# A change to a kernel

A Trainium2 kernel in raw Bass. Each change is traced through the code before it is run; then its result is given, and at the end why.

## The inputs

The reference program's inputs, by name, type and shape:

~~~text
x: float32 [1250, 1024]
src: int32 [40000]
dst: int32 [40000]
L0_gnn_rms_w: float32 [1024]
L0_gnn_W_down: float32 [1024, 256]
L0_gnn_Wl: float32 [256, 256]
L0_gnn_Wr: float32 [256, 256]
L0_gnn_att: float32 [4, 64]
L0_gnn_W_up: float32 [256, 1024]
L0_mix_Wq: float32 [1024, 1024]
L0_mix_bq: float32 [1024]
L0_mix_Wk: float32 [1024, 1024]
L0_mix_bk: float32 [1024]
L0_mix_Wv: float32 [1024, 1024]
L0_mix_bv: float32 [1024]
L0_mix_Wo: float32 [1024, 1024]
L0_mix_bo: float32 [1024]
L0_ffn_gate_w: float32 [512, 1024]
L0_ffn_up_w: float32 [512, 1024]
L0_ffn_down_w: float32 [1024, 512]
L0_ffn_s_in: float32 [1]
L0_ffn_s_in_down: float32 [1]
~~~

## The kernel

This version passes the check below. Parts that the changes do not touch are left out, as marked.

~~~python
import math
from contextlib import ExitStack
import concourse.bass as bass
from concourse import mybir
ALU = mybir.AluOpType
ACT = mybir.ActivationFunctionType
AX = mybir.AxisListType
F32 = mybir.dt.float32
BF16 = mybir.dt.bfloat16
I32 = mybir.dt.int32
U8 = mybir.dt.uint8
P = 128
N = 1250
E = 40000
D = 1024
HID = 256
H = 4
DH = HID // H
MR = DH + 1
HR = DH + 2
SLOPE = 0.2
ROW = H * HR
I = 512
C = 10
NC = N // C
KB = D // P
R = 6
RPC = 9
SLOTS = R * RPC
LAST = C * RPC - 1
PAD = 64
DG_HI, DG_LO = 40, 32
TC = E // NC
PIECES = 4
TP = TC // PIECES
NEG = -1.0e30
LN_EPS = 1e-5
RMS_EPS = 1e-6
FP4_MAX, FP8_MAX = 6.0, 448.0
QB = 16
SCALE = (D // 16) ** -0.5
EXPONENT = 0x7F800000
TIE_UP = 1.0 + 2.0 ** -22
HALF = 512
NH2 = N // 5
GRAM_AT, GROUP_US = 115.0, {"gram": 9.0, "p0": 4.0, "base": 7.7}
FIRST_ROUND_US, ROUND_US = 206.0, 8.6
GRAM = ([(m, 1) for m in range(4)] + [(m, 0) for m in range(4)] + [(m, 1) for m in range(4, 8)]
        + [(m, 0) for m in range(4, 8)])
def product_groups():
    g = []
    for n in range(5):
        g += [("hid", 2 * n, "act"), ("hid", 2 * n + 1, "act")]
    g += [("lr", c, "act") for c in range(C)] + [("lin", 0, "act")]
    for kind, eng in (("gram", "act"), ("p", "dve"), ("kv", "dve"), ("t1", "act"), ("t2", "act")):
        if kind == "p":
            g.append(("p0", 0, "dve"))
        g += [(kind, i, eng) for i in range(16)]
    g += [("bias", 0, "dve"), ("bias", 1, "dve")] + [("base", i, "act") for i in range(2 * C)]
    return g
def gps_layer(nc, x, src, dst, rms_w, w_down, wl, wr, att, w_up, wq, bq, wk_t, bk, wv_t, bv,
# ... lines 62 to 69 left out
    with ExitStack() as ctx:
        def sb(name, shape, dt=F32):
            return ctx.enter_context(nc.sbuf_tensor(name, shape, dt))
        def ps(name, shape, dt=F32):
            return ctx.enter_context(nc.psum_tensor(name, shape, dt))
        def sem(name):
            return ctx.enter_context(nc.semaphore(name))
        msg_table = nc.dram_tensor("msg_table", (N, ROW), F32, kind="Internal").ap()
        src_table = nc.dram_tensor("src_table", (1, E + PAD), I32, kind="Internal").ap()
        csr_dram = nc.dram_tensor("csr_dram", (2, DG_HI * DG_LO), F32, kind="Internal").ap()
        gu_dram = nc.dram_tensor("gu_dram", (P, KB, D), BF16, kind="Internal").ap()
        dn_dram = nc.dram_tensor("dn_dram", (P, 4, D), BF16, kind="Internal").ap()
# ... lines 82 to 94 left out
        round_mem = sb("round_mem", [P, 4 * (R + 1) * ROW + SLOTS * H + R * HID])
        xg = [round_mem[0:NC, i * (R + 1) * ROW:(i + 1) * (R + 1) * ROW].rearrange("p (j f) -> p j f", j=R + 1)
              for i in range(4)]
        m0 = 4 * (R + 1) * ROW
# ... lines 99 to 102 left out
        prod_mem = round_mem[:, 7872:]
        acc_sb = sb("acc_sb", [NC, C, ROW])
        z = sb("z", [NC, 3, R + 1, H])
        pz = sb("pz", [NC, 2, R + 1, H])
        idx = sb("idx", [NC, C, SLOTS], I32)
        unused = sb("unused", [NC, C, SLOTS], U8)
# ... lines 109 to 117 left out
        stats = sb("stats", [NC, 2, 6])
        rstd = sb("rstd", [NC, C])
        rrms = sb("rrms", [NC, C])
        small = sb("small", [NC, C])
        less_mean = sb("less_mean", [NC, C])
        minus_half = sb("minus_half", [NC, C])
        colsum = sb("colsum", [P, KB])
        p0_sb = sb("p0_sb", [P, KB])
# ... lines 126 to 153 left out
        tail_x_in = [sem("tail_x_in0"), sem("tail_x_in1")]
        wt_out = [sem("wt_out0"), sem("wt_out1")]
        stored = sem("stored")
        neigh_in = sem("neigh_in")
        xg_in = [sem(f"xg_in{i}") for i in range(4)]
        pool_const = sem("pool_const")
        pool_step = sem("pool_step")
        dve_step = sem("dve_step")
        act_step = sem("act_step")
        stats_done = sem("stats_done")
        rstd_done = sem("rstd_done")
        xhat_done = sem("xhat_done")
        wd_scaled, watt_done = sem("wd_scaled"), sem("watt_done")
        xt_tp, xt_taken = sem("xt_tp"), sem("xt_taken")
        digits_done, hist_read = sem("digits_done"), sem("hist_read")
        tot_done, off_done, csr_done = sem("tot_done"), sem("off_done"), sem("csr_done")
        flag_in, flag_all = sem("flag_in"), sem("flag_all")
        order_done, over_done = sem("order_done"), sem("over_done")
        sort_const, sort_count, sort_sum, sort_row, sort_part, sort_place, sort_src, sort_pick, sort_put, sorted_src = (
            sem(f"sort_{k}") for k in ("const", "count", "sum", "row", "part", "place", "src", "pick", "put", "done"))
        sort_dve, over_tick = sem("sort_dve"), sem("over_tick")
        over_edge, over_near, over_idx, over_xg, over_z, over_e, over_dve = (
            sem(f"over_{k}") for k in ("edge", "near", "idx", "xg", "z", "e", "dve"))
        start_done, idx_done = sem("start_done"), sem("idx_done")
        acc_full = sem("acc_full")
        acc_taken = {"act": sem("acc_taken_act"), "dve": sem("acc_taken_dve")}
        w_quantized = sem("w_quantized")
        wmax_done, gmax_done = sem("wmax_done"), sem("gmax_done")
        w_scaled, w_spread, w_rounded = sem("w_scaled"), sem("w_spread"), sem("w_rounded")
        q_scaled, q_spread, q_rounded = sem("q_scaled"), sem("q_spread"), sem("q_rounded")
        h_scaled, h_spread, h_rounded = sem("h_scaled"), sem("h_spread"), sem("h_rounded")
        wq_done, wq_tp, wq_taken = sem("wq_done"), sem("wq_tp"), sem("wq_taken")
        colsum_done = sem("colsum_done")
        lin_done = sem("lin_done")
        z_done, e_done, mul_done, sum_done = sem("z_done"), sem("e_done"), sem("mul_done"), sem("sum_done")
        acc_zeroed = sem("acc_zeroed")
        gnn_norm = sem("gnn_norm")
        gt_tp, gt_taken = sem("gt_tp"), sem("gt_taken")
        base_done = sem("base_done")
        ln2_done = sem("ln2_done")
        x2_full, x2_done = sem("x2_full"), sem("x2_done")
        stats2_done, rstd2_done = sem("stats2_done"), sem("rstd2_done")
        q_done, q_tp, q_taken = sem("q_done"), sem("q_tp"), sem("q_taken")
        gu_full, silu_done, hid_done = sem("gu_full"), sem("silu_done"), sem("hid_done")
        h_done, h_tp, h_taken = sem("h_done"), sem("h_tp"), sem("h_taken")
        down_full, y_done = sem("down_full"), sem("y_done")
        base = xhat
        ones_row = wslot[0][0:1, 2560:2560 + P]
        bias_row = wslot[0][0:1, 2560 + P:2560 + P + D]
        wup_sb = big_a[:, 0:2 * D].rearrange("p (k d) -> p k d", k=2)
        x_tile = [big_a[0:NC, (2 + i) * D:(3 + i) * D] for i in range(2)]
        ln2 = [big_a[0:NC, (4 + i) * D:(5 + i) * D] for i in range(2)]
        qa = big_a[0:NC, 6 * D:7 * D]
        silu = [big_a[0:NC, 7 * D + i * I:7 * D + (i + 1) * I] for i in range(2)]
        tail_mem = xhat_t[:, :, :].rearrange("p k n -> p (k n)")
        hidden = tail_mem[0:NC, 0:I]
        q_bf = [tail_mem[0:NC, (1 + i) * I:(2 + i) * I].bitcast(BF16) for i in range(2)]
        q_t = [tail_mem[:, (3 + i) * I:(4 + i) * I].bitcast(BF16).rearrange("p (k n) -> p k n", k=KB) for i in range(2)]
        h_bf = [tail_mem[0:NC, 5 * I + i * 256:5 * I + (i + 1) * 256].bitcast(BF16) for i in range(2)]
        h_t = [tail_mem[:, 6 * I + i * 256:6 * I + (i + 1) * 256].bitcast(BF16).rearrange("p (k n) -> p k n", k=4)
               for i in range(2)]
        gnn_tr = tail_mem[:, 7 * I:7 * I + 2 * N].rearrange("p (k n) -> p k n", k=2)
        tail_qs = tail_mem[0:NC, 7 * I + 2 * N:7 * I + 2 * N + 9 * 64].rearrange("p (a b) -> p a b", a=9)
        q_factors = [(tail_qs[:, 2 * i], tail_qs[:, 2 * i + 1]) for i in range(2)]
        h_factors = [(tail_qs[:, 4, 32 * i:32 * (i + 1)], tail_qs[:, 5, 32 * i:32 * (i + 1)]) for i in range(2)]
        gnn_out = [xr_sb[:, c, 0:HID] for c in range(C)]
        wgu_sb = wslot[1][:, :].bitcast(BF16).rearrange("p (k d) -> p k d", k=KB)
# ... lines 221 to 250 left out
        before = m_mem[0:NC, 1600:1600 + NC]
# ... lines 252 to 278 left out
        def view(n, d=HALF):
            return wslot[n % 2][:, :].rearrange("p (k d) -> p k d", d=d)
        block = ctx.enter_context(nc.Block())
        def turned_after(i):
            return [4 + i] if i < 4 else [3 + i] if 5 <= i <= 8 else []
        @block.sync
        def _(sp):
# ... lines 286 to 293 left out
            sp.dma_start(wlr_sb[:, :, HID:2 * HID], wr.rearrange("(k p) d -> p k d", p=P)).then_inc(gnn_w_in, 16)
            with nc.allow_non_contiguous_dma(reason="columns of small vectors"):
                for v, to in ((rms_w, rms_col), (bv, bv_col), (bq, bq_col)):
                    sp.dma_start(to[:], v.rearrange("(k p) -> p k", p=P)).then_inc(consts_in, 16)
            sp.dma_start(att_sb[:, :, 0:DH], att.unsqueeze(0).to_broadcast([P, H, DH])).then_inc(consts_in, 16)
            sp.dma_start(s_in_bc[:, 0:1], s_in.rearrange("(a b) -> a b", a=1).to_broadcast([P, 1])).then_inc(consts_in, 16)
            sp.dma_start(s_in_bc[:, 1:2], s_in_down.rearrange("(a b) -> a b", a=1).to_broadcast([P, 1])).then_inc(consts_in, 16)
            sp.dma_start(view(0, D), uses[0][1]).then_inc(w_in[0], 16)
            sp.wait_ge(hist_read, PIECES)
            sp.dma_start(view(1, D), uses[1][1]).then_inc(w_in[1], 16)
            for q in range(12):
# ... lines 305 to 312 left out
                if q == 4:
                    sp.wait_ge(acc_taken["act"], taken[index_of["lin", 0]])
                    sp.dma_start(msg_table.rearrange("(c p) f -> p c f", p=NC), acc_sb[:]).then_inc(table_out, 16)
                    sp.wait_ge(w_quantized, 1)
                    sp.dma_start(view(2), uses[2][1]).then_inc(w_in[0], 16)
# ... lines 318 to 330 left out
            sp.wait_ge(acc_full, index_of["gram", 15] + 1)
            sp.dma_start(bv_bc, bv.rearrange("(a d) -> a d", a=1).to_broadcast([P, D])).then_inc(vb_in, 16)
            sp.dma_start(bk_bc, bk.rearrange("(a d) -> a d", a=1).to_broadcast([P, D])).then_inc(vb_in, 16)
            for n in range(5, 11):
                sp.wait_ge(acc_full, read_by[n - 2])
# ... lines 336 to 353 left out
        def _(pool):
            steps = [0]
            def step(ins):
                steps[0] += 1
                ins.then_inc(pool_step, 1)
                pool.wait_ge(pool_step, steps[0])
            def by_block(to, factor, n):
                nb = n // QB
                v = to.rearrange("p (b i) -> p b i", i=QB)
                return nc.gpsimd.tensor_tensor(v, v, factor.unsqueeze(2).to_broadcast([to.shape[0], nb, QB]), ALU.mult)
            def enter_piece(q):
                pool.wait_ge(w_scaled, q + 1)
                by_block(wslot[(q // 4) % 2][:, (q % 4) * D:(q % 4 + 1) * D], w_factors[q % 2][1], D).then_inc(w_spread, 1)
            def leave_piece(q):
                pool.wait_ge(w_rounded, q + 1)
                by_block(wq_bf[q % 2], w_factors[q % 2][0], D).then_inc(wq_done, 1)
            def largest_weight(n):
                pool.wait_ge(wmax_done, n + 1)
                nc.gpsimd.partition_all_reduce(gmax[:, n:n + 1], wmax[:], P, bass.bass_isa.ReduceOp.max).then_inc(gmax_done, 1)
# ... lines 373 to 380 left out
            nc.gpsimd.iota(node_i, pattern=[[NC, C]], base=0, channel_multiplier=1).then_inc(pool_const, 1)
            nc.gpsimd.memset(minus_half[:], -0.5).then_inc(pool_const, 1)
            nc.gpsimd.memset(ones32, 1.0).then_inc(pool_const, 1)
            nc.gpsimd.memset(acc_sb[:], 1.0).then_inc(pool_const, 1)
            nc.gpsimd.memset(tick[:], 1.0).then_inc(over_tick, 1)
            pool.wait_ge(over_tick, 1)
# ... lines 387 to 390 left out
            pool.wait_ge(stats_done, 1)
            nc.gpsimd.tensor_tensor(rstd[:], small[:], minus_half[:], ALU.pow).then_inc(rstd_done, 1)
            pool.wait_ge(consts_in, 96)
            pool.wait_ge(gnn_w_in, 48)
            nc.gpsimd.tensor_tensor(wd_sb, wd_sb, rms_col[:].unsqueeze(2).to_broadcast([P, KB, HID]),
                                    ALU.mult).then_inc(wd_scaled, 1)
            pool.wait_ge(stats_done, 2)
            nc.gpsimd.tensor_tensor(rrms[:], small[:], minus_half[:], ALU.pow).then_inc(rstd_done, 1)
            pool.wait_ge(flag_in, 1)
            nc.gpsimd.partition_all_reduce(flags_all[:, 0:1], flags[:, 0:1], P, bass.bass_isa.ReduceOp.max).then_inc(flag_all, 1)
# ... lines 401 to 411 left out
            with pool.If(unordered > 0):
# ... lines 413 to 419 left out
                pool.wait_ge(sort_count, 2)
                pool.dma_start(is_node, csr_dram[0, 0:N].unsqueeze(0).to_broadcast([NC, N])).then_inc(sort_row, 16)
                pool.wait_ge(sort_place, 1)
                pool.wait_ge(sort_src, 16)
# ... lines 424 to 442 left out
            pool.wait_ge(table_out, 16)
            rounds_over = pool.value_load(flags_i[0:1, 1:2], min_val=0, max_val=E)
            with pool.If(rounds_over > 0):
                pool.wait_ge(wq_tp, 12)
                with pool.Fori(0, rounds_over) as r:
                    for c in range(C):
                        pool.wait_ge(over_tick, r * (2 * C) + (2 * c + 1))
                        pool.wait_ge(over_edge, r * C + (c + 1))
                        nc.gpsimd.tensor_tensor(tick[:, 1:2], tick[:, 1:2], tick[:, 1:2], ALU.mult).then_inc(over_tick, 1)
                        pool.indirect_dma_start(near_i, None, src_table, bass.IndirectOffsetOnAxis(edge_i, 1)).then_inc(over_near, 16)
                        pool.wait_ge(over_tick, r * (2 * C) + (2 * c + 2))
                        pool.wait_ge(over_idx, r * C + (c + 1))
                        nc.gpsimd.tensor_tensor(tick[:, 1:2], tick[:, 1:2], tick[:, 1:2], ALU.mult).then_inc(over_tick, 1)
                        for j in range(R):
                            pool.indirect_dma_start(xg[0][:, j, :], None, msg_table,
                                                    bass.IndirectOffsetOnAxis(idx_over[:, j:j + 1], 0)).then_inc(over_xg, 16)
                pool.wait_ge(over_done, 1)
            def add_x(c):
                if c < C:
                    if c == 0:
                        pool.wait_ge(acc_taken["act"], count["act"])
                    pool.wait_ge(tail_x_in[c % 2], 16 * (c // 2 + 1))
                    nc.gpsimd.tensor_tensor(base[:, c, :], base[:, c, :], x_tile[c % 2], ALU.add).then_inc(base_done, 1)
            def complete(g):
                c, r = divmod(g, RPC)
                if r == 0:
                    if g >= 1:
                        pool.wait_ge(lin_done, g)
                    step(nc.gpsimd.tensor_scalar(beside, unused[:, c, :].unsqueeze(2).to_broadcast([NC, SLOTS, H]), NEG, None, ALU.mult))
                    step(nc.gpsimd.tensor_tensor(beside, beside, xr_sb[:, c, DH:H * MR:MR].unsqueeze(1).to_broadcast([NC, SLOTS, H]), ALU.add))
                pool.wait_ge(xg_in[g % 4], 16 * R * (g // 4 + 1))
                lin = xg[g % 4][:, 0:R, DH:ROW:HR]
                nc.gpsimd.tensor_tensor(lin, lin, beside[:, r * R:(r + 1) * R, :], ALU.add).then_inc(lin_done, 1)
            for g in range(C * RPC):
                c, r = divmod(g, RPC)
                if g == LAST - 1:
                    add_x(0)
                if g == 1:
                    pool.wait_ge(wq_tp, 12)
                if g >= 4:
                    pool.wait_ge(sum_done, g - 3)
                for j in range(R):
                    pool.indirect_dma_start(xg[g % 4][:, j, :], None, msg_table,
                                            bass.IndirectOffsetOnAxis(idx[:, c, r * R + j:r * R + j + 1], 0)).then_inc(xg_in[g % 4], 16)
                if g >= 1:
                    complete(g - 1)
            complete(LAST)
            add_x(1)
            for k in range(-1, C + 1):
                c = k + 1
                if c < C:
                    pool.wait_ge(stats2_done, c + 1)
                    step(nc.gpsimd.tensor_tensor(rstd[:, c:c + 1], small[:, c:c + 1], minus_half[:, 0:1], ALU.pow))
                    nc.gpsimd.tensor_tensor(less_mean[:, c:c + 1], less_mean[:, c:c + 1], rstd[:, c:c + 1],
                                            ALU.mult).then_inc(rstd2_done, 1)
                if 0 <= k - 1 < C:
                    pool.wait_ge(h_scaled, k)
                    by_block(hidden, h_factors[(k - 1) % 2][1], I).then_inc(h_spread, 1)
                if c < C:
                    pool.wait_ge(q_scaled, c + 1)
                    by_block(ln2[c % 2], q_factors[c % 2][1], D).then_inc(q_spread, 1)
                if 0 <= k - 1 < C:
                    pool.wait_ge(h_rounded, k)
                    by_block(h_bf[(k - 1) % 2], h_factors[(k - 1) % 2][0], I).then_inc(h_done, 1)
                add_x(k + 3)
                if c < C:
                    pool.wait_ge(q_rounded, c + 1)
                    by_block(q_bf[c % 2], q_factors[c % 2][0], D).then_inc(q_done, 1)
        @block.tensor
        def _(pe):
            done = [0]
            def group(kind, i, products):
                n = index_of[kind, i]
                assert n == done[0]
                done[0] += 1
                if n >= 4:
                    pe.wait_ge(acc_taken[groups[n - 4][2]], taken[n - 4])
                for o, a, b, first, last in products:
                    if first is None:
                        mm = nc.tensor.transpose(o(acc[:, n % 4, :]), a, b)
                    else:
                        mm = nc.tensor.matmul(o(acc[:, n % 4, :]), a, b, start=first, stop=last)
                mm.then_inc(acc_full, 1)
            def count_receivers(q):
                pe.wait_ge(digits_done, q + 1)
                hi, lo = one_hot[q % 2]
                for t in range(TP):
                    mm = nc.tensor.matmul(hist_ps, hi[:, t, :], lo[:, t, :],
                                          start=(q == 0 and t == 0), stop=(q == PIECES - 1 and t == TP - 1))
                mm.then_inc(hist_read, 1)
            pe.wait_ge(pool_const, 1)
# ... lines 534 to 555 left out
            def turn_weights(first, last):
                for q in range(first, last):
                    pe.wait_ge(wq_done, q + 1)
                    if q >= 2:
                        pe.wait_ge(wq_taken, q - 1)
                    for k in range(KB):
                        mm = nc.tensor.transpose(tpb[:, q % 2, k * P:(k + 1) * P], wq_bf[q % 2][:, k * P:(k + 1) * P], identb[:])
                    mm.then_inc(wq_tp, 1)
# ... lines 564 to 588 left out
            for i in range(16):
                m, h = GRAM[i]
                if i < 12:
                    group("gram", i, [(lambda a: a, xhat[:, c, m * P:(m + 1) * P], xhat[:, c, h * HALF:(h + 1) * HALF],
                                       c == 0, c == C - 1) for c in range(C)])
                else:
                    if i == 12:
                        pe.wait_ge(acc_taken["act"], taken[index_of["gram", 3]])
# ... lines 597 to 638 left out
            def turn_attention(c):
                if c >= 2:
                    pe.wait_ge(gt_taken, c - 1)
                pe.wait_ge(gnn_norm, c + 1)
                for k in range(2):
                    mm = nc.tensor.transpose(tp[:, c % 2, k * NC:(k + 1) * NC], gnn_out[c][:, k * P:(k + 1) * P], ident[0:NC, 0:NC])
                mm.then_inc(gt_tp, 1)
# ... lines 646 to 648 left out
            def up(c):
                if c >= 1:
                    pe.wait_ge(x2_done, c)
                else:
                    pe.wait_ge(acc_taken["act"], count["act"])
                pe.wait_ge(gt_taken, c + 1)
                for h in range(2):
                    for k in range(2):
                        mm = nc.tensor.matmul(acc[0:NC, h, :], gnn_tr[:, k, c * NC:(c + 1) * NC],
                                              wup_sb[:, k, h * HALF:(h + 1) * HALF], start=(k == 0), stop=(k == 1))
                mm.then_inc(x2_full, 1)
            def turn_q(c):
                pe.wait_ge(q_done, c + 1)
                if c >= 1:
                    pe.wait_ge(q_taken, c)
                for k in range(KB):
                    mm = nc.tensor.transpose(tpb[:, 0, k * P:k * P + NC], q_bf[c % 2][:, k * P:(k + 1) * P], identb[0:NC, 0:NC])
                mm.then_inc(q_tp, 1)
            def gate_up(c):
                pe.wait_ge(q_taken, c + 1)
                if c >= 1:
                    pe.wait_ge(hid_done, c)
                for h in range(2):
                    for k in range(KB):
                        mm = nc.tensor.matmul(acc[0:NC, 2 + h, :], q_t[c % 2][:, k, 0:NC], wgu_sb[:, k, h * HALF:(h + 1) * HALF],
                                              start=(k == 0), stop=(k == KB - 1))
                mm.then_inc(gu_full, 1)
# ... lines 676 to 705 left out
        for n in range(index_of["gram", 0], len(groups)):
            kind, i, _ = groups[n]
            at = max(at, freed.get(n - 4, 0))
            if i == 0 and kind in ("p", "kv", "t1", "t2", "base"):
                at = max(at, freed[n - 1])
            at += GROUP_US.get(kind, 6.9) if kind != "gram" or i < 12 else 2.0
            if kind == "gram" and i < 9:
                freed[n] = at + 1.5
                continue
            round_of[n] = max(0, math.ceil((at - FIRST_ROUND_US) / ROUND_US))
            freed[n] = max(at, FIRST_ROUND_US + round_of[n] * ROUND_US) + 1.5
        def due(engine, g):
            return [n for n in round_of if groups[n][2] == engine
                    and (round_of[n] == g if g is not None else round_of[n] >= C * RPC)]
        def gt_round(c):
            return max((c + 1) * RPC + 2, 1 + max(g for g in range(C * RPC + 1) if due("act", g if g < C * RPC else None)))
        @block.scalar
        def _(act):
            def normalize(c):
                act.wait_ge(rstd2_done, c + 1)
                if c >= 2:
                    act.wait_ge(q_done, c - 1)
                nc.scalar.activation(ln2[c % 2], base[:, c, :], ACT.Identity, scale=rstd[:, c:c + 1],
                                     bias=less_mean[:, c:c + 1]).then_inc(ln2_done, 1)
            def take_attention(c):
                act.wait_ge(gt_tp, c + 1)
                nc.scalar.copy(gnn_tr[:, :, c * NC:(c + 1) * NC],
                               tp[:, c % 2, 0:2 * NC].rearrange("p (k n) -> p k n", k=2)).then_inc(gt_taken, 1)
            def piece(q):
                act.wait_ge(wq_tp, q + 1)
                if q >= 2:
                    act.wait_ge(wt_out[q % 2], 16 * (q // 2))
                if q < 8:
                    nc.scalar.copy(wt_stage[q % 2], tpb[:, q % 2, :]).then_inc(wq_taken, 1)
                else:
                    nc.scalar.copy(wt_stage[q % 2].rearrange("p (i j o) -> p j i o", i=4, j=2),
                                   tpb[:, q % 2, :].rearrange("p (j i o) -> p j i o", i=4, j=2)).then_inc(wq_taken, 1)
            def take(n):
# ... lines 744 to 751 left out
                elif kind == "lr":
                    if i == 0:
                        act.wait_ge(rstd_done, 2)
                        act.wait_ge(pool_const, 7)
                    nc.scalar.activation(acc_sb[:, i, :].rearrange("p (h d) -> p h d", d=HR)[:, :, 0:DH],
                                         a[0:NC, 0:HID].rearrange("p (h d) -> p h d", d=DH), ACT.Copy, scale=rrms[:, i:i + 1])
                    nc.scalar.activation(xr_sb[:, i, :].rearrange("p (h d) -> p h d", d=MR)[:, :, 0:DH],
                                         a[0:NC, HID:2 * HID].rearrange("p (h d) -> p h d", d=DH), ACT.Copy,
                                         scale=rrms[:, i:i + 1]).then_inc(t, 1)
                elif kind == "lin":
                    for c in range(C):
                        b = 2 * H * c
                        nc.scalar.activation(acc_sb[:, c, DH:ROW:HR], a[0:NC, b:b + H], ACT.Copy, scale=rrms[:, c:c + 1])
                        ins = nc.scalar.activation(xr_sb[:, c, DH:H * MR:MR], a[0:NC, b + H:b + 2 * H], ACT.Copy,
                                                   scale=rrms[:, c:c + 1])
                    ins.then_inc(t, 1)
                elif kind == "gram":
                    m, h = GRAM[i]
# ... lines 770 to 772 left out
                elif kind == "t2":
                    mb, nb = divmod(m, 2)
                    if i == 15:
                        nc.scalar.activation(ones_row, ident[0:1, :], ACT.Identity, scale=0.0, bias=1.0)
                    nc.scalar.activation(mat_a[:, 4 * h + mb, nb * HALF:(nb + 1) * HALF], a, ACT.Copy, scale=SCALE).then_inc(t, 1)
                elif kind == "base":
                    c, h = divmod(i, 2)
# ... lines 780 to 789 left out
                    take(index_of["hid", c])
            piece(0)
            for c in range(C):
                take(index_of["lr", c])
            take(index_of["lin", 0])
            for q in range(1, 4):
                piece(q)
            for i in range(9):
                take(index_of["gram", i])
                for q in turned_after(i):
                    piece(q)
            handled = {index_of["gram", i] for i in range(9)}
            act.wait_ge(order_done, 2)
            rounds_over = act.value_load(flags_i[0:1, 1:2], min_val=0, max_val=E)
            with act.If(rounds_over > 0):
                with act.Fori(0, rounds_over) as r:
                    for c in range(C):
                        act.wait_ge(over_z, r * C + (c + 1))
                        nc.scalar.activation(pz[:, 0], z[:, 0], ACT.Exp).then_inc(over_e, 1)
                act.wait_ge(over_done, 1)
            for g in range(C * RPC):
                c, r = divmod(g, RPC)
                for n in due("act", g):
                    if n not in handled:
                        take(n)
                for i in range(C - 1):
                    if gt_round(i) == g:
                        take_attention(i)
                if g == LAST - 1:
                    normalize(0)
                act.wait_ge(z_done, g + 1)
                nc.scalar.activation(pz[:, g % 2], z[:, g % 3], ACT.Exp).then_inc(e_done, 1)
                act.wait_ge(e_done, g + 1)
                for j in range(R + 1):
                    if j == R and g >= 1:
                        act.wait_ge(sum_done, g)
                    for h in range(H):
                        cols = slice(h * HR, (h + 1) * HR)
                        of = xg[g % 4][:, j, cols] if j < R else acc_sb[:, c, cols]
                        ins = nc.scalar.activation(xg[g % 4][:, j, cols], of, ACT.Copy, scale=pz[:, g % 2, j, h:h + 1])
                ins.then_inc(mul_done, 1)
            assert not due("act", None) and gt_round(C - 2) < LAST - 2
            for k in range(-1, C + 1):
                if k == 0:
                    take_attention(C - 1)
                if 1 <= k + 1 < C:
                    normalize(k + 1)
                c = k
                if 0 <= c < C:
                    act.wait_ge(gu_full, c + 1)
                    if c >= 2:
                        act.wait_ge(hid_done, c - 1)
                    nc.scalar.activation(silu[c % 2], acc[0:NC, 2, :], ACT.Silu, scale=cscale[0:NC, 0:1]).then_inc(silu_done, 1)
                c = k - 1
                if 0 <= c < C:
                    act.wait_ge(h_tp, c + 1)
                    if c >= 2:
                        act.wait_ge(down_full, c - 1)
                    nc.scalar.copy(h_t[c % 2][:, :, 0:NC], tpb[:, 1, 0:4 * P].rearrange("p (k n) -> p k n", k=4)[:, :, 0:NC]).then_inc(h_taken, 1)
                c = k + 1
                if 0 <= c < C:
                    act.wait_ge(q_tp, c + 1)
                    if c >= 2:
                        act.wait_ge(gu_full, c - 1)
                    nc.scalar.copy(q_t[c % 2][:, :, 0:NC], tpb[:, 0, :].rearrange("p (k n) -> p k n", k=KB)[:, :, 0:NC]).then_inc(q_taken, 1)
        @block.vector
        def _(dve):
            steps = [0]
            def step(ins):
                steps[0] += 1
                ins.then_inc(dve_step, 1)
                dve.wait_ge(dve_step, steps[0])
            def scales(amax, g, p, nb, factors):
                sc8, inv = factors
                e, magic = (t[:, 0:nb] for t in ((qs[:, 0], qs[:, 1]) if p == P else (tail_qs[:, 6], tail_qs[:, 7])))
                step(nc.vector.tensor_scalar(sc8, amax, 1.0 / FP4_MAX, g, ALU.mult, ALU.mult))
                step(nc.vector.tensor_scalar(sc8, sc8, FP8_MAX, 0.0, ALU.min, ALU.max))
                step(nc.vector.tensor_scalar(e.bitcast(I32), sc8.bitcast(I32), EXPONENT, None, ALU.bitwise_and))
                step(nc.vector.tensor_scalar(magic, e, 2.0 ** -6, 1.5 * 2.0 ** 20, ALU.max, ALU.mult))
                step(nc.vector.tensor_tensor(sc8, sc8, magic, ALU.add))
                step(nc.vector.tensor_tensor(sc8, sc8, magic, ALU.subtract))
                step(nc.vector.tensor_scalar(e, sc8, 2.0 ** -9, None, ALU.max))
                step(nc.vector.reciprocal(magic, e))
                return nc.vector.tensor_scalar(inv, magic, g, TIE_UP, ALU.mult, ALU.mult)
            def round_to_fp4(v, to, t):
                step(nc.vector.tensor_scalar(t.bitcast(I32), v.bitcast(I32), EXPONENT, None, ALU.bitwise_and))
                step(nc.vector.tensor_scalar(t, t, 1.0, 4.0, ALU.max, ALU.min))
                step(nc.vector.scalar_tensor_tensor(v, t, 1.5 * 2.0 ** 22, v, ALU.mult, ALU.add))
                step(nc.vector.scalar_tensor_tensor(to, t, -1.5 * 2.0 ** 22, v, ALU.mult, ALU.add))
                return nc.vector.tensor_scalar(to, to, FP4_MAX, -FP4_MAX, ALU.min, ALU.max)
            def block_max(to, v):
                return nc.vector.tensor_reduce(to, v.rearrange("p (b i) -> p b i", i=QB), AX.X, ALU.max,
                                               apply_absolute_value=True)
            for c in range(C):
# ... lines 884 to 886 left out
                step(nc.vector.bn_aggr(mean_var[:, c, :], stats[:].rearrange("p a b -> p (a b)")))
            nc.vector.tensor_scalar(small[:], mean_var[:, :, 1], LN_EPS, None, ALU.add).then_inc(stats_done, 1)
            dve.wait_ge(rstd_done, 1)
            for c in range(C):
                nc.vector.tensor_scalar(xhat[:, c, :], xhat[:, c, :], mean_var[:, c, 0:1], rstd[:, c:c + 1],
                                        ALU.subtract, ALU.mult).then_inc(xhat_done, 1)
            step(nc.vector.tensor_tensor(small[:], rstd[:], rstd[:], ALU.mult))
            step(nc.vector.tensor_tensor(small[:], small[:], mean_var[:, :, 1], ALU.mult))
            nc.vector.tensor_scalar(small[:], small[:], RMS_EPS, None, ALU.add).then_inc(stats_done, 1)
            dve.wait_ge(pool_const, 7)
            dve.wait_ge(edges_in, 48)
# ... lines 898 to 910 left out
            def one_hots(q):
                if q >= 2:
                    dve.wait_ge(hist_read, q - 1)
                for i, w in enumerate((DG_HI, DG_LO)):
                    ins = nc.vector.tensor_tensor(one_hot[q % 2][i],
                                                  digit_f[:, i, q * TP:(q + 1) * TP].unsqueeze(2).to_broadcast([NC, TP, w]),
                                                  iota_b[:, 0:w].unsqueeze(1).to_broadcast([NC, TP, w]), ALU.is_equal)
                ins.then_inc(digits_done, 1)
            for q in range(2):
                one_hots(q)
            def weight_max(n):
                dve.wait_ge(w_in[n % 2], 16 * (n // 2 + 1))
                if n >= 1:
                    dve.wait_ge(gmax_done, n)
                step(block_max(blk_max, wslot[n % 2][:, :]))
                nc.vector.tensor_reduce(wmax[:], blk_max, AX.X, ALU.max).then_inc(wmax_done, 1)
            def weight_scale(n):
                dve.wait_ge(gmax_done, n + 1)
                step(nc.vector.reciprocal(cscale[:, n:n + 1], gmax[:, n:n + 1]))
                step(nc.vector.tensor_scalar(gs[:, n:n + 1], cscale[:, n:n + 1], FP8_MAX * FP4_MAX, None, ALU.mult))
            def piece_scales(q):
                n, i = divmod(q, 4)
                if q >= 2:
                    dve.wait_ge(wq_done, q - 1)
                scales(blk_max[:, i * 64:(i + 1) * 64], gs[:, n:n + 1], P, 64, w_factors[q % 2]).then_inc(w_scaled, 1)
            def piece_rounded(q):
                dve.wait_ge(w_spread, q + 1)
                if q >= 2:
                    dve.wait_ge(wq_tp, q - 1)
                round_to_fp4(wslot[(q // 4) % 2][:, (q % 4) * D:(q % 4 + 1) * D], wq_bf[q % 2], wt).then_inc(w_rounded, 1)
            def weight_end(n):
                dve.wait_ge(w_rounded, 4 * n + 4)
                s = s_in_bc[:, 0:1] if n < 2 else s_in_bc[:, 1:2]
                step(nc.vector.tensor_scalar(cscale[:, n:n + 1], gs[:, n:n + 1], s, None, ALU.mult))
                nc.vector.reciprocal(cscale[:, n:n + 1], cscale[:, n:n + 1]).then_inc(w_quantized, 1)
# ... lines 946 to 1023 left out
            for n in (1, 2):
# ... lines 1025 to 1027 left out
                for q in range(4 * n, 4 * n + 4):
                    if q < 4 * n + 3:
                        piece_scales(q + 1)
                    if q == 10:
                        dve.wait_ge(neigh_in, 16 * C)
                        node_b = node_f[:].unsqueeze(2).to_broadcast([NC, C, SLOTS])
                        deg_b = deg_f[:].unsqueeze(2).to_broadcast([NC, C, SLOTS])
                        slot_b = iota_f[:, 0:SLOTS].unsqueeze(1).to_broadcast([NC, C, SLOTS])
                        step(nc.vector.tensor_tensor(t_idx, neigh, node_b, ALU.subtract))
                        step(nc.vector.tensor_tensor(lt_idx, slot_b, deg_b, ALU.is_lt))
# ... lines 1038 to 1042 left out
            for k in range(KB):
                ins = nc.vector.tensor_reduce(colsum[:, k:k + 1], xhat_t[:, k, :], AX.X, ALU.add)
            ins.then_inc(colsum_done, 1)
            def take(n):
                kind, i, _ = groups[n]
                dve.wait_ge(acc_full, n + 1)
                a = acc[:, n % 4, :]
                t = acc_taken["dve"]
                h, m = divmod(i, 8)
                cols = slice(h * HALF, (h + 1) * HALF)
                if kind == "p0":
                    nc.vector.scalar_tensor_tensor(p0_sb[:], bv_col[:], float(N), a[:, 0:KB], ALU.mult, ALU.add).then_inc(t, 1)
                elif kind == "p":
                    dve.wait_ge(vb_in, 32)
                    nc.vector.scalar_tensor_tensor(mat_b[:, m, cols], bv_bc[:, cols], colsum[:, m:m + 1], a,
                                                   ALU.mult, ALU.add).then_inc(t, 1)
                elif kind == "kv":
                    nc.vector.scalar_tensor_tensor(mat_a[:, m, cols], bk_bc[:, cols], p0_sb[:, m:m + 1], a,
                                                   ALU.mult, ALU.add).then_inc(t, 1)
                elif kind == "bias":
                    dve.wait_ge(bo_in, 16)
                    cols = slice(i * HALF, (i + 1) * HALF)
                    nc.vector.scalar_tensor_tensor(bias_row[:, cols], a[0:1, :], SCALE, bias_row[:, cols],
                                                   ALU.mult, ALU.add).then_inc(t, 1)
            m4 = msum.rearrange("p (j h d) -> p j h d", j=R, d=DH)
            m_flat = msum.rearrange("p (j f) -> p j f", j=R)
            att_b = att_sb[0:NC].rearrange("p h d -> p (h d)").unsqueeze(1).to_broadcast([NC, R, HID])
            def add_receiver(g):
                dve.wait_ge(xg_in[g % 4], 16 * R * (g // 4 + 1))
                c = g // RPC
                return nc.vector.tensor_tensor(m4, xg[g % 4][:, 0:R, :].rearrange("p j (h d) -> p j h d", d=HR)[:, :, :, 0:DH],
                                               xr_sb[:, c, :].rearrange("p (h d) -> p h d", d=MR)[:, :, 0:DH].unsqueeze(1)
                                               .to_broadcast([NC, R, H, DH]), ALU.add)
            def close(g):
                c, r = divmod(g, RPC)
                dve.wait_ge(mul_done, g + 1)
                nc.vector.tensor_reduce(acc_sb[:, c, :], xg[g % 4].rearrange("p j f -> p f j"), AX.X, ALU.add).then_inc(sum_done, 1)
                if r == RPC - 1:
                    dve.wait_ge(sum_done, g + 1)
                    heads = acc_sb[:, c, :].rearrange("p (h d) -> p h d", d=HR)
                    den = stats[:, 0, 0:H]
                    step(nc.vector.tensor_scalar(den, heads[:, :, MR], 1e-16, None, ALU.add))
                    step(nc.vector.reciprocal(den, den))
                    nc.vector.tensor_tensor(gnn_out[c].rearrange("p (h d) -> p h d", d=DH), heads[:, :, 0:DH],
                                            den.unsqueeze(2).to_broadcast([NC, H, DH]), ALU.mult).then_inc(gnn_norm, 1)
            for w in wt_out:
                dve.wait_ge(w, 16 * 6)
            rounds_over = dve.value_load(flags_i[0:1, 1:2], min_val=0, max_val=E)
            with dve.If(rounds_over > 0):
                seq = [0]
                def link(ins, r):
                    seq[0] += 1
                    ins.then_inc(over_dve, 1)
                    dve.wait_ge(over_dve, seq[0] if r is None else r * LINKS + (3 + seq[0]))
                LINKS = 18 * C
                nc.vector.tensor_scalar(next_edge, start_f[:], float(SLOTS), None, ALU.add).then_inc(over_dve, 1)
                nc.vector.tensor_scalar(left, deg_f[:], float(-SLOTS), None, ALU.add).then_inc(over_dve, 1)
                nc.vector.tensor_copy(slot_f, iota_f[:, 0:R]).then_inc(over_dve, 1)
                dve.wait_ge(over_dve, 3)
                with dve.Fori(0, rounds_over) as r:
                    for c in range(C):
                        node = node_f[:, c:c + 1]
                        nc.vector.tensor_scalar(edge_i, next_edge[:, c:c + 1], float(E), None, ALU.min).then_inc(over_edge, 1)
                        link(nc.vector.tensor_scalar(mine, slot_f, left[:, c:c + 1], None, ALU.is_lt), r)
                        link(nc.vector.tensor_scalar(none_f, slot_f, left[:, c:c + 1], NEG, ALU.is_gt, ALU.mult), r)
                        dve.wait_ge(over_near, r * (16 * C) + 16 * (c + 1))
                        link(nc.vector.tensor_scalar(near_f, near_i, node, None, ALU.subtract), r)
                        link(nc.vector.tensor_tensor(near_f, near_f, mine, ALU.mult), r)
                        nc.vector.tensor_scalar(idx_over, near_f, node, None, ALU.add).then_inc(over_idx, 1)
                        dve.wait_ge(over_xg, r * (16 * R * C) + 16 * R * (c + 1))
                        link(nc.vector.tensor_tensor(m4, xg[0][:, 0:R, :].rearrange("p j (h d) -> p j h d", d=HR)[:, :, :, 0:DH],
                                                     xr_sb[:, c, :].rearrange("p (h d) -> p h d", d=MR)[:, :, 0:DH].unsqueeze(1).to_broadcast([NC, R, H, DH]),
                                                     ALU.add), r)
                        link(nc.vector.scalar_tensor_tensor(m_flat, m_flat, 0.0, att_b, ALU.max, ALU.mult), r)
                        link(nc.vector.tensor_reduce(z[:, 0, 0:R, :], m4, AX.X, ALU.add), r)
                        link(nc.vector.tensor_tensor(z[:, 0, 0:R, :], z[:, 0, 0:R, :], xg[0][:, 0:R, DH:ROW:HR], ALU.add), r)
                        link(nc.vector.tensor_tensor(z[:, 0, 0:R, :], z[:, 0, 0:R, :], xr_sb[:, c, DH:H * MR:MR].unsqueeze(1).to_broadcast([NC, R, H]), ALU.add), r)
                        link(nc.vector.tensor_tensor(z[:, 0, 0:R, :], z[:, 0, 0:R, :], none_f.unsqueeze(2).to_broadcast([NC, R, H]), ALU.add), r)
                        link(nc.vector.tensor_copy(z[:, 0, R, :], top_first[:, c, :]), r)
                        link(nc.vector.tensor_reduce(top_first[:, c, :], z[:, 0].rearrange("p j h -> p h j"), AX.X, ALU.max), r)
                        link(nc.vector.tensor_tensor(z[:, 0], z[:, 0], top_first[:, c, :].unsqueeze(1).to_broadcast([NC, R + 1, H]), ALU.subtract), r)
                        dve.nop().then_inc(over_z, 1)
                        dve.wait_ge(over_e, r * C + (c + 1))
                        for j in range(R + 1):
                            of = xg[0][:, j, :] if j < R else acc_sb[:, c, :]
                            ins = nc.vector.tensor_tensor(xg[0][:, j, :].rearrange("p (h d) -> p h d", d=HR), of.rearrange("p (h d) -> p h d", d=HR),
                                                          pz[:, 0, j, :].unsqueeze(2).to_broadcast([NC, H, HR]), ALU.mult)
                            if j >= R - 1:
                                link(ins, r)
                        link(nc.vector.tensor_reduce(acc_sb[:, c, :], xg[0].rearrange("p j f -> p f j"), AX.X, ALU.add), r)
                        link(nc.vector.tensor_scalar(next_edge[:, c:c + 1], next_edge[:, c:c + 1], float(R), None, ALU.add), r)
                        link(nc.vector.tensor_scalar(left[:, c:c + 1], left[:, c:c + 1], float(-R), None, ALU.add), r)
                    assert seq[0] == LINKS, seq
                dve.nop().then_inc(over_done, 1)
            def residual(c):
                dve.wait_ge(x2_full, c + 1)
                dve.wait_ge(base_done, c + 1)
                nc.vector.tensor_tensor(base[:, c, :].rearrange("p (a b) -> p a b", a=2), acc[0:NC, 0:2, :],
                                        base[:, c, :].rearrange("p (a b) -> p a b", a=2), ALU.add).then_inc(x2_done, 1)
                dve.wait_ge(x2_done, c + 1)
                nc.vector.bn_stats(stats[:, 0, :], base[:, c, 0:HALF])
                step(nc.vector.bn_stats(stats[:, 1, :], base[:, c, HALF:D]))
                step(nc.vector.bn_aggr(mean_var[:, c, :], stats[:].rearrange("p a b -> p (a b)")))
                nc.vector.tensor_scalar(less_mean[:, c:c + 1], mean_var[:, c, 0:1], -1.0, None, ALU.mult)
                nc.vector.tensor_scalar(small[:, c:c + 1], mean_var[:, c, 1:2], LN_EPS, None, ALU.add).then_inc(stats2_done, 1)
            small_max = tail_qs[:, 8]
            def row_scales(c):
                dve.wait_ge(ln2_done, c + 1)
                step(block_max(small_max, ln2[c % 2]))
                if c >= 2:
                    dve.wait_ge(q_done, c - 1)
                scales(small_max, s_in_bc[0:NC, 0:1], NC, 64, q_factors[c % 2]).then_inc(q_scaled, 1)
            def rows_rounded(c):
                dve.wait_ge(q_spread, c + 1)
                if c >= 2:
                    dve.wait_ge(q_tp, c - 1)
                round_to_fp4(ln2[c % 2], q_bf[c % 2], qa).then_inc(q_rounded, 1)
            def hidden_scales(c):
                dve.wait_ge(silu_done, c + 1)
                nc.vector.scalar_tensor_tensor(hidden, acc[0:NC, 3, :], cscale[0:NC, 1:2], silu[c % 2], ALU.mult, ALU.mult).then_inc(hid_done, 1)
                dve.wait_ge(hid_done, c + 1)
                step(block_max(small_max[:, 0:32], hidden))
                if c >= 2:
                    dve.wait_ge(h_done, c - 1)
                scales(small_max[:, 0:32], s_in_bc[0:NC, 1:2], NC, 32, h_factors[c % 2]).then_inc(h_scaled, 1)
            def hidden_rounded(c):
                dve.wait_ge(h_spread, c + 1)
                if c >= 2:
                    dve.wait_ge(h_tp, c - 1)
                round_to_fp4(hidden, h_bf[c % 2], qa[:, 0:I]).then_inc(h_rounded, 1)
            def finish(c):
                dve.wait_ge(down_full, c + 1)
                nc.vector.scalar_tensor_tensor(base[:, c, :].rearrange("p (a b) -> p a b", a=2), tp[0:NC, 0:2, :],
                                               cscale[0:NC, 2:3], base[:, c, :].rearrange("p (a b) -> p a b", a=2),
                                               ALU.mult, ALU.add).then_inc(y_done, 1)
            step(add_receiver(0))
            for g in range(C * RPC):
                c, r = divmod(g, RPC)
                for n in due("dve", g):
                    take(n)
                if g == LAST - 2:
                    residual(0)
                if g == LAST:
                    row_scales(0)
                zz, top = z[:, g % 3], z[:, (g + 1) % 3, R, :]
                if g >= 2:
                    dve.wait_ge(e_done, g - 1)
                if r == 0:
                    step(nc.vector.tensor_copy(zz[:, R, :], top_first[:, c, :]))
                step(nc.vector.scalar_tensor_tensor(m_flat, m_flat, 0.0, att_b, ALU.max, ALU.mult))
                step(nc.vector.tensor_reduce(zz[:, 0:R, :], m4, AX.X, ALU.add))
                dve.wait_ge(lin_done, g + 1)
                step(nc.vector.tensor_tensor(zz[:, 0:R, :], zz[:, 0:R, :], xg[g % 4][:, 0:R, DH:ROW:HR], ALU.add))
                step(nc.vector.tensor_reduce(top, zz.rearrange("p j h -> p h j"), AX.X, ALU.max))
                nc.vector.tensor_tensor(zz, zz, top.unsqueeze(1).to_broadcast([NC, R + 1, H]), ALU.subtract).then_inc(z_done, 1)
                dve.wait_ge(z_done, g + 1)
                if g + 1 < C * RPC:
# ... lines 1200 to 1219 left out
def kernel(x, src, dst, L0_gnn_rms_w, L0_gnn_W_down, L0_gnn_Wl, L0_gnn_Wr, L0_gnn_att, L0_gnn_W_up, L0_mix_Wq,
# ... lines 1221 to 1232 left out
    for name, a in given.items():
        a = np.ascontiguousarray(a)
        arrays[f"in_{name}"] = a
        args[name] = nc.dram_tensor(f"in_{name}", a.shape, mybir.dt.from_np(a.dtype), kind="ExternalInput").ap()
    args["out"] = nc.dram_tensor("out_x", (N, D), F32, kind="ExternalOutput").ap()
# ... lines 1238 to 1241 left out
~~~

## The check

Each version is built for the chip and then run in the instruction-level simulator with its race detector on. The run must end, and the outputs must be finite and agree with the reference within bounds. A version can fail by a data race, a semaphore race, a deadlock, NaN or inf, wrong values, a read of memory that it has not written, or a refusal by the build. The simulator fills memory that was never written with NaN and refuses most reads of bytes that still belong to an earlier tile.

## Change 1, to the kernel above

~~~diff
--- before.py
+++ after.py
@@ -184,7 +184,7 @@
         h_scaled, h_spread, h_rounded = sem("h_scaled"), sem("h_spread"), sem("h_rounded")
         wq_done, wq_tp, wq_taken = sem("wq_done"), sem("wq_tp"), sem("wq_taken")
         colsum_done = sem("colsum_done")
-        lin_done = sem("lin_done")
+        lin_done, rescaled = sem("lin_done"), sem("rescaled")
         z_done, e_done, mul_done, sum_done = sem("z_done"), sem("e_done"), sem("mul_done"), sem("sum_done")
         acc_zeroed = sem("acc_zeroed")
         gnn_norm = sem("gnn_norm")
@@ -473,28 +473,40 @@
                 pool.wait_ge(xg_in[g % 4], 16 * R * (g // 4 + 1))
                 lin = xg[g % 4][:, 0:R, DH:ROW:HR]
                 nc.gpsimd.tensor_tensor(lin, lin, beside[:, r * R:(r + 1) * R, :], ALU.add).then_inc(lin_done, 1)
+            def invert_deviation(c):
+                pool.wait_ge(stats2_done, c + 1)
+                step(nc.gpsimd.tensor_tensor(rstd[:, c:c + 1], small[:, c:c + 1], minus_half[:, 0:1], ALU.pow))
+                nc.gpsimd.tensor_tensor(less_mean[:, c:c + 1], less_mean[:, c:c + 1], rstd[:, c:c + 1],
+                                        ALU.mult).then_inc(rstd2_done, 1)
+            def rescale(g):
+                if g >= 1:
+                    pool.wait_ge(sum_done, g)
+                pool.wait_ge(e_done, g + 1)
+                nc.gpsimd.tensor_tensor(xg[g % 4][:, R, :].rearrange("p (h d) -> p h d", d=HR),
+                                        acc_sb[:, g // RPC, :].rearrange("p (h d) -> p h d", d=HR),
+                                        pz[:, g % 2, R, :].unsqueeze(2).to_broadcast([NC, H, HR]), ALU.mult).then_inc(rescaled, 1)
             for g in range(C * RPC):
                 c, r = divmod(g, RPC)
                 if g == LAST - 1:
                     add_x(0)
                 if g == 1:
                     pool.wait_ge(wq_tp, 12)
-                if g >= 4:
-                    pool.wait_ge(sum_done, g - 3)
+                if g >= 3:
+                    rescale(g - 3)
                 for j in range(R):
                     pool.indirect_dma_start(xg[g % 4][:, j, :], None, msg_table,
                                             bass.IndirectOffsetOnAxis(idx[:, c, r * R + j:r * R + j + 1], 0)).then_inc(xg_in[g % 4], 16)
                 if g >= 1:
                     complete(g - 1)
             complete(LAST)
+            invert_deviation(0)
+            for g in range(LAST - 2, LAST + 1):
+                rescale(g)
             add_x(1)
             for k in range(-1, C + 1):
                 c = k + 1
-                if c < C:
-                    pool.wait_ge(stats2_done, c + 1)
-                    step(nc.gpsimd.tensor_tensor(rstd[:, c:c + 1], small[:, c:c + 1], minus_half[:, 0:1], ALU.pow))
-                    nc.gpsimd.tensor_tensor(less_mean[:, c:c + 1], less_mean[:, c:c + 1], rstd[:, c:c + 1],
-                                            ALU.mult).then_inc(rstd2_done, 1)
+                if 1 <= c < C:
+                    invert_deviation(c)
                 if 0 <= k - 1 < C:
                     pool.wait_ge(h_scaled, k)
                     by_block(hidden, h_factors[(k - 1) % 2][1], I).then_inc(h_spread, 1)
@@ -820,13 +832,10 @@
                 act.wait_ge(z_done, g + 1)
                 nc.scalar.activation(pz[:, g % 2], z[:, g % 3], ACT.Exp).then_inc(e_done, 1)
                 act.wait_ge(e_done, g + 1)
-                for j in range(R + 1):
-                    if j == R and g >= 1:
-                        act.wait_ge(sum_done, g)
+                for j in range(R):
                     for h in range(H):
                         cols = slice(h * HR, (h + 1) * HR)
-                        of = xg[g % 4][:, j, cols] if j < R else acc_sb[:, c, cols]
-                        ins = nc.scalar.activation(xg[g % 4][:, j, cols], of, ACT.Copy, scale=pz[:, g % 2, j, h:h + 1])
+                        ins = nc.scalar.activation(xg[g % 4][:, j, cols], xg[g % 4][:, j, cols], ACT.Copy, scale=pz[:, g % 2, j, h:h + 1])
                 ins.then_inc(mul_done, 1)
             assert not due("act", None) and gt_round(C - 2) < LAST - 2
             for k in range(-1, C + 1):
@@ -1076,6 +1085,7 @@
             def close(g):
                 c, r = divmod(g, RPC)
                 dve.wait_ge(mul_done, g + 1)
+                dve.wait_ge(rescaled, g + 1)
                 nc.vector.tensor_reduce(acc_sb[:, c, :], xg[g % 4].rearrange("p j f -> p f j"), AX.X, ALU.add).then_inc(sum_done, 1)
                 if r == RPC - 1:
                     dve.wait_ge(sum_done, g + 1)
~~~

### Trace

1. The diff, hunk by hunk.
 - The semaphore `rescaled` is added beside `lin_done`.
 - On Pool, `invert_deviation(c)` names the old `rstd`/`less_mean` block.
 - `rescale(g)` reads `acc_sb[:, g // RPC, :]` and `pz[:, g % 2, R, :]`, writes row R of `xg[g % 4]`, and increments `rescaled`.
 - In Pool's gather loop, the wait `sum_done >= g - 3` for g >= 4 becomes `rescale(g - 3)` for g >= 3.
 - After `complete(LAST)`, Pool runs `invert_deviation(0)`, then rescale 87, 88, 89, then `add_x(1)`. The tail loop inverts only for c >= 1.
 - ScalarE multiplies rows 0..5 only and drops its wait on `sum_done`.
 - `close(g)` also waits `rescaled >= g + 1`.

2. Legality of the new instruction. The output and first input are [NC, H, HR] = [125, 4, 66]. The other input is `pz` row R, [125, 4], broadcast to [125, 4, 66]. All are float32 in SBUF, and 4 * 66 = 264 = `ROW`. GpSimd has no PSUM access, and none is asked of it. No buffer grows. One semaphore is added against the 256 on the core, of which some are reserved; the printed names come short of that.

3. Does the value stay the same? The old ScalarE code multiplied `acc_sb[:, c, cols]` per head by `pz[:, g % 2, j, h:h + 1]` with j = R. The new one applies the same factor to the same 66 columns. Row R is then summed by the seven-row `tensor_reduce` in `close`, so every summand remains.

4. Is `acc_sb` ready for Pool at g = 0? Pool's own `pool.wait_ge(table_out, 16)` follows the DMA that SP issues after `acc_taken["act"]` has reached the lin group, so the ScalarE writes are complete. If there are overflow rounds, Pool waits `over_done`, which VectorE raises after its linked writes. For g >= 1, `pool.wait_ge(sum_done, g)` is met by `close(g - 1)`. The write of `acc_sb` in `close(g)` waits `rescaled >= g + 1`. Both directions are ordered.

5. Row R of `xg[g % 4]`: its last reader is `close(g - 4)`, covered by `sum_done >= g`. At g = 0 the region may alias earlier data through `round_mem`. The old ScalarE write came after exponential 0, and Pool's write waits `e_done >= 1`, met by that same exponential. The write is no earlier in the ordering.

6. Did the gathers lose protection? Gather g reuses the buffer of g - 4 and needs `sum_done >= g - 3`.
 - g = 3: `rescale(0)` has no sum wait, and buffer 3 is fresh.
 - g = 4: `rescale(1)` waits `sum_done >= 1`.
 - g = 50: `rescale(47)` waits 47.
 - g = 89: `rescale(86)` waits 86.
 The values equal the removed wait.

7. `pz` has two buffers and Pool now reads row R of one. Can exponential g + 2 overwrite it before `rescale(g)` has read it? ScalarE waits only `z_done >= g + 3`. VectorE needs `lin_done >= g + 3` for that, raised by `complete(g + 2)` in Pool iteration g + 3, after `rescale(g)` in the same iteration. The Trainium skill's TensorE page calls GPSIMD strict FIFO per Q7 core. Its GPSIMD page warns that cores may drift apart, yet says an instruction completes only when all eight have finished. Every core thus finishes its share of the rescale before its share of `complete`, so `lin_done` covers it. This holds for g up to 86.

8. The tail differs: `complete(89)` precedes `rescale(87)`, so `lin_done` does not cover exponential 89 against `rescale(87)`, both on `pz[:, 1]`. The remaining order is `close(87)`, which waits `rescaled >= 88`. If `close(87)` is issued by round 88, then `z_done` 90 follows it and the pair is ordered. The calls of `close` are in the left-out lines after `if g + 1 < C * RPC:`. The old ScalarE loop ended round g by waiting `sum_done >= g`, which fits `close(g - 1)` in round g but does not prove it. No printed line shows the pair unordered; this point stays open.

9. ScalarE without the sum wait: exponential g overwrites `pz` rows 0..5, which its own multiplies of g - 2 read earlier; these come before exponential g - 1 in its queue, and ScalarE has passed `act.wait_ge(e_done, g)` for that exponential, which covers them. The multiplies of g still follow `act.wait_ge(e_done, g + 1)`. `z` reuse stays guarded by VectorE's `e_done >= g - 1`.

10. Cycles in the main loop. `close(g)` needs `rescale(g)` in Pool iteration g + 3. To reach it Pool needs `sum_done >= g - 1` for `rescale(g - 1)`, gathers g + 1 landed for `complete(g + 1)`, then `sum_done >= g` and `e_done >= g + 1`. These come from closes up to g - 1 and from z of round g, all before `close(g)`. First trip: `close(0)` needs iteration 3, which needs `e_done >= 1`; `lin_done` 1 came in iteration 1. Iteration 1's `wq_tp >= 12` belongs to weight work that VectorE finishes before its rounds, as its `wt_out` waits show.

11. `add_x(0)` stands in iteration 88, before `rescale(85)`, and waits for all ScalarE takes. The assertion `gt_round(C - 2) < LAST - 2` puts the last take at round 85 or earlier. Round 85 on ScalarE needs z of round 84, and VectorE may enter round 85 after closes up to 84 at most; `rescale(84)` was in iteration 87. No loop forms.

12. Tail order. `invert_deviation(0)` waits `stats2_done >= 1` from `residual(0)` at the head of VectorE round 87. That needs `base_done` 1 from iteration 88 and earlier closes, at most `close(86)`, whose rescale is in iteration 89. Both precede the inversion. ScalarE's `normalize(0)` in round 88 needs `rstd2_done` 1 before exponential 88. `rescale(88)` waits `e_done >= 89`, so the inversion must precede it, and it does. `row_scales(0)` in round 89 needs `ln2_done` 1, then available. `rescale(89)` needs `sum_done` 89 and `e_done` 90, neither needing `add_x(1)` on the printed lines.

13. Semaphore accounting: `rescaled` is raised once per g, 0..86 in the loop and 87..89 after it, 90 in all; `close(89)` needs 90. Pool alone raises it. `rstd2_done` reaches 10: one early, nine in the loop. The `pool_step` counts follow program order, since the helper increments at each call.

14. Weighing: operands, counts and both directions of `acc_sb` close, and the tail has no cycle. The riskiest new access is Pool's read of `pz` row R, closed by `lin_done` up to 86 and for 87 by `dve.wait_ge(rescaled, g + 1)`, given a close one round behind. The forecast is a pass, with a tail race as the leftover risk.

Verdict before the run: it passes the check (chance of passing: 82 in 100).

### Result

The version passed the check.

## Why change 1 passed

A near version deadlocked:

~~~text
DeadlockException: Deadlock detected!
simulate(): machine quiescent with 46 timeline(s) still parked — deadlock:
  core 0 I-11522: parked on SemWait { wait: SyncWait { sync_type: semaphore, id: 203, ant_name: Some("ln2_done"), wait_mode: sem_ge_imm, wait_value: Some(1), wait_reg: None }, receive_overhead_ns: 7 }
  core 0 I-143: parked on SemWait { wait: SyncWait { sync_type: semaphore, id: 202, ant_name: Some("base_done"), wait_mode: sem_ge_imm, wait_value: Some(2), wait_reg: None }, receive_overhead_ns: 0 }
[cut]
~~~

From that version to this one:

~~~diff
--- before.py
+++ after.py
@@ -474,4 +474,9 @@
                 lin = xg[g % 4][:, 0:R, DH:ROW:HR]
                 nc.gpsimd.tensor_tensor(lin, lin, beside[:, r * R:(r + 1) * R, :], ALU.add).then_inc(lin_done, 1)
+            def invert_deviation(c):
+                pool.wait_ge(stats2_done, c + 1)
+                step(nc.gpsimd.tensor_tensor(rstd[:, c:c + 1], small[:, c:c + 1], minus_half[:, 0:1], ALU.pow))
+                nc.gpsimd.tensor_tensor(less_mean[:, c:c + 1], less_mean[:, c:c + 1], rstd[:, c:c + 1],
+                                        ALU.mult).then_inc(rstd2_done, 1)
             def rescale(g):
                 if g >= 1:
@@ -495,4 +500,5 @@
                     complete(g - 1)
             complete(LAST)
+            invert_deviation(0)
             for g in range(LAST - 2, LAST + 1):
                 rescale(g)
@@ -500,9 +506,6 @@
             for k in range(-1, C + 1):
                 c = k + 1
-                if c < C:
-                    pool.wait_ge(stats2_done, c + 1)
-                    step(nc.gpsimd.tensor_tensor(rstd[:, c:c + 1], small[:, c:c + 1], minus_half[:, 0:1], ALU.pow))
-                    nc.gpsimd.tensor_tensor(less_mean[:, c:c + 1], less_mean[:, c:c + 1], rstd[:, c:c + 1],
-                                            ALU.mult).then_inc(rstd2_done, 1)
+                if 1 <= c < C:
+                    invert_deviation(c)
                 if 0 <= k - 1 < C:
                     pool.wait_ge(h_scaled, k)
~~~

The weakest place is the tail of Pool's queue, where `rescale(88)` waits `e_done >= 89`. ScalarE gives that count only after `normalize(0)`, called at `g == LAST - 1` (88) ahead of exponential 88. `normalize(0)` waits `rstd2_done >= 1`, which only Pool raises. The line that keeps it right is `invert_deviation(0)`, placed before `for g in range(LAST - 2, LAST + 1)`. Its own wait, `stats2_done >= 1`, is met by `residual(0)` in VectorE round 87, whose `base_done` 1 comes from `add_x(0)` in iteration 88.

The near version inverted row 0 only in the tail loop, after all three rescales. Pool then stood at `rescale(88)`, ScalarE at `normalize(0)`, and neither could move. The message fits. `ln2_done` at 1 is awaited by `row_scales(0)` in VectorE round 89, and `normalize(0)` is what raises it. `base_done` at 2 comes from `add_x(1)`, behind the rescales; its waiter is likely an SP reload in left-out lines. The parked Pool and ScalarE waits are not in the printed part of the message; their places are read from the code.

The rule comes from the code: each engine meets its waits in program order, so the increment must precede the wait that depends on it.

Elsewhere `rescale(g - 3)` keeps the old `sum_done` bound for the gathers, and `close` waits `rescaled`.

On a chip. No chip run of this version is shown, and a pass in the simulator leaves that open.

The trace in hindsight. The forecast was right. Step 12 decided it: it put `rstd2_done` 1 before exponential 88, noted that `rescale(88)` waits `e_done >= 89`, and concluded that the inversion must come first. That is exactly the cycle of the near version. Step 8 rested on left-out calls of `close` and left exponential 89 against `rescale(87)` open; the passing run, with the race detector on, reports no such race. The near message also fits a lagging close, since VectorE reached `row_scales(0)` in round 89 without `close(88)` being possible. Step 10 relied on weight work only partly printed.

To carry over. When work with a wait on another engine is moved into an in-order queue near a phase change, list what that other engine waits for before its increment, and check that every such signal raised by the same queue stands ahead of the moved wait.
